# A change to a kernel

A Trainium2 kernel in raw Bass. Each change is traced through the code before it is run; then its result is given, and at the end why.

## The inputs

From the reference program:

~~~python
kernel_name = 'mk_cond_resid_d1_seqx_r2_8d1098'
_drawn_inputs = setup_inputs
def setup_inputs(seed: int=0):
    np.random.seed(seed)
    _w = jnp.asarray
    def _rec_inputs():
        import jax
        import jax.numpy as jnp
        _rk = jax.random.key(seed)
        x = -0.0003929 + 0.9999 * jax.random.normal(jax.random.fold_in(_rk, 1), (64, 128, 2048), jnp.float32)
        _lenS = 128 - jax.random.randint(jax.random.fold_in(_rk, 7), (64,), 0, max(1, 128 // 4) + 1, jnp.int32)
        _lenS2 = 128 - jax.random.randint(jax.random.fold_in(_rk, 8), (64,), 0, max(1, 128 // 4) + 1, jnp.int32)
        itok_B_8_3872 = jax.random.randint(jax.random.fold_in(_rk, 11), (64,), 8, 3873, jnp.int32)
        return (x, itok_B_8_3872)
    x, itok_B_8_3872 = _rec_inputs()
    def _L0_cond_setup():
        import math
        import jax, jax.numpy as jnp
        import numpy as np
        H, N, B, L = (128, 64, 16, 2048)
        DT_MIN, DT_MAX = (0.001, 0.1)
        def _get_kernel(log_dt, C, log_A_real, A_imag, length):
            Cc = C[..., 0] + 1j * C[..., 1]
            dt = jnp.exp(log_dt)
            A = -jnp.exp(log_A_real) + 1j * A_imag
            dtA = A * dt[:, None]
            P = dtA[:, :, None] * jnp.arange(length, dtype=jnp.float32)
            Cs = Cc * (jnp.exp(dtA) - 1.0) / A
            K = 2.0 * jnp.einsum('hn,hnl->hl', Cs, jnp.exp(P)).real
            return K
        key = jax.random.key(seed)
        ks = jax.random.split(key, 6)
        u = jax.random.normal(ks[0], (B, H, L), dtype=jnp.float32)
        length = jax.random.randint(ks[1], (B,), 0, L)
        log_dt = jax.random.uniform(ks[2], (H,), dtype=jnp.float32) * (math.log(DT_MAX) - math.log(DT_MIN)) + math.log(DT_MIN)
        C = jax.random.normal(ks[3], (H, N, 2), dtype=jnp.float32)
        log_A_real = jnp.log(0.5 * jnp.ones((H, N), dtype=jnp.float32))
        A_imag = math.pi * jnp.broadcast_to(jnp.arange(N, dtype=jnp.float32), (H, N))
        D = jax.random.normal(ks[4], (H,), dtype=jnp.float32)
        return {'u': u, 'length': length, 'log_dt': log_dt, 'C': C, 'log_A_real': log_A_real, 'A_imag': A_imag, 'D': D}
    _L0_cond_all = _L0_cond_setup()
    _L0_cond_in = {k: v for k, v in _L0_cond_all.items() if k in ('log_dt', 'C', 'log_A_real', 'A_imag', 'D')}
    del _L0_cond_all
    return {'x': x, 'itok_B_8_3872': itok_B_8_3872, 'L0_cond_log_dt': _L0_cond_in['log_dt'], 'L0_cond_C': _L0_cond_in['C'], 'L0_cond_log_A_real': _L0_cond_in['log_A_real'], 'L0_cond_A_imag': _L0_cond_in['A_imag'], 'L0_cond_D': _L0_cond_in['D']}
def setup_inputs(seed=0):
    import zlib
    import numpy as np
    out = dict(_drawn_inputs(seed))
    spreads = {'L0_cond_log_A_real': (-0.6931471824645996, 0.2)}
    factors = {}
    for name, (base, spread) in spreads.items():
        noise = np.random.default_rng([zlib.crc32(name.encode()), seed]).standard_normal(out[name].shape)
        drawn = base * np.exp(spread * noise) if base else spread * noise
        out[name] = jnp.asarray(drawn.astype(out[name].dtype))
    for name, factor in factors.items():
        out[name] = (out[name] * factor).astype(out[name].dtype)
    return out
~~~

## The kernel

This version passes the check below. Parts that the changes do not touch are left out, as marked.

~~~python
import math
from contextlib import ExitStack
import concourse.bass as bass
from concourse import mybir
ALU = mybir.AluOpType
ACT = mybir.ActivationFunctionType
F32 = mybir.dt.float32
F32R = mybir.dt.float32r
I32 = mybir.dt.int32
B, H, L, N = 64, 128, 2048, 64
P = 128
BLK = 128
CHUNK = 2 * BLK
HALF = L // 2
CPH = HALF // CHUNK
NC = 2 * CPH
SQ = 16
SLOTS = 6
GROUPS = H // SLOTS
KROW = 384
PAD = BLK - 1
POWERS = [2 ** k for k in range(11)]
# ... lines 23 to 37 stand in the diff
T_END = len(STEPS)
WARM_TABLES, WARM_LOOP, WARM_SCAN = 32, 18, 10
BY_VECTOR = [20, 21, 23, 26, 29, 31, 33]
def s4d_kernel(nc, x, length, log_dt, C, log_A_real, A_imag, D, out):
    ctx = ExitStack()
    with ctx:
        def sb(name, shape, dt=F32):
            return ctx.enter_context(nc.sbuf_tensor(name, shape, dt))
        def sem(name):
            return ctx.enter_context(nc.semaphore(name))
        krows = nc.dram_tensor("krows", [H, KROW], F32)
        prm = sb("prm", [P, 1 + N])
        cin = sb("cin", [P, 2 * N])
        aim = sb("aim", [P, N])
        dall = sb("dall", [P, H])
        dsel = sb("dsel", [P, 1])
        ilen = sb("ilen", [P, 1], I32)
        flen = sb("flen", [P, 1])
        ex0 = sb("ex0", [P, 1 + N])
        wide = sb("wide", [P, 3 * NPOW * N])
        em1 = sb("em1", [P, N])
# ... lines 59 to 68 stand in the diff
        B2 = sb("B2", [P, H, SQ])
        q1 = sb("q1", [P, NPOW * N])
# ... lines 71 to 91 stand in the diff
        flo = [sb(f"flo{i}", [P, CHUNK], F32R) for i in range(2)]
        traw = [sb(f"traw{i}", [P, CHUNK]) for i in range(2)]
        thi = [sb(f"thi{i}", [P, CHUNK], F32R) for i in range(2)]
        tlo = [sb(f"tlo{i}", [P, CHUNK], F32R) for i in range(2)]
        npn = NPOW * N
        def view(t, a=0):
            return t[:, a:a + npn].rearrange("p (k n) -> p k n", n=N)
        arg = view(q4)
        lre = view(lre_flat[:])
        NB = room[:].rearrange("p s t -> p (s t)").rearrange("p (i c n) -> p i c n", i=SQ, n=N)
        NX = xall[:, 3:SLOTS, :].rearrange("p s t -> p (s t)").rearrange("p (i c n) -> p i c n", i=SQ, n=N)
        w2_flat = W2[:].rearrange("p a h i -> p (a h i)")
        mag, sn, sh = (view(w2_flat, q * npn) for q in range(3))
        ang, lim = view(wide), view(wide, npn)
# ... lines 106 to 108 left out
        xt = [bank("xt_even"), bank("xt_odd")]
        vb = [bank(f"v{i}") for i in range(2)]
        yb = [[bank(f"y{i}{k}") for k in range(2)] for i in range(2)]
        pro = [vb[0], vb[1], yb[0][0], yb[0][1], yb[1][0], yb[1][1]]
        l1r, norm, g_re, g_im, t1, t2, t3 = (small[:, i, :] for i in range(7))
        ar, ai = ex0[:, 1:1 + N], aim[:]
        s_prm = sem("s_prm")
        s_ca = sem("s_ca")
        s_len = sem("s_len")
# ... lines 118 to 126 left out
        s_g = sem("s_g")
        s_nb = sem("s_nb")
        s_ny = sem("s_ny")
        s_nx = sem("s_nx")
        s_nxp = sem("s_nxp")
# ... lines 132 to 141 stand in the diff
        s_kz = sem("s_kz")
        s_kd = sem("s_kd")
        s_x = [sem(f"s_x{i}") for i in range(SLOTS)]
        s_out = [sem(f"s_out{i}") for i in range(SLOTS)]
        s_t = [sem(f"s_t{i}") for i in range(2)]
# ... lines 147 to 169 stand in the diff
            for j in range(SLOTS):
                body(0, j)
            with eng.Fori(1, GROUPS - 1) as g:
                for j in range(SLOTS):
                    body(g, j)
            for h in range((GROUPS - 1) * SLOTS, H):
                body(h // SLOTS, h % SLOTS)
        def e_bank(j):
            return yb[(j + 1) % 2][1][:, 0:2 * P]
        def on(g, j, d):
# ... lines 180 to 185 stand in the diff
            return slice(SQ // 2, SQ) if n == 0 else slice(0, SQ // 2)
        def level(eng, link, table, re, im, first, temps, k, lo=0, hi=N):
            m = 2 ** k
            old, new = slice(SQ - m, SQ), slice(SQ - 2 * m, SQ - m)
            c, s = (t[:, first + k, lo:hi].unsqueeze(1).broadcast_to([P, m, hi - lo]) for t in (lre, lim))
            rc, is_, rs, ic = (t[:, 0:(hi - lo) * m].rearrange("p (m n) -> p m n", m=m) for t in temps)
            eng.tensor_tensor(rc, table[:, old, re, lo:hi], c, ALU.mult)
            eng.tensor_tensor(is_, table[:, old, im, lo:hi], s, ALU.mult)
            eng.tensor_tensor(rs, table[:, old, re, lo:hi], s, ALU.mult)
            link(eng.tensor_tensor(ic, table[:, old, im, lo:hi], c, ALU.mult))
            eng.tensor_tensor(table[:, new, re, lo:hi], rc, is_, ALU.subtract)
            return eng.tensor_tensor(table[:, new, im, lo:hi], rs, ic, ALU.add)
        def minus(eng, table, n):
            return eng.tensor_scalar(table[:, half(n), 2, :], table[:, half(n), 0, :], -1.0, None, ALU.mult)
        def filled(eng, t):
            eng.wait_ge(s_fill[t % BANKS], t // BANKS + 1)
        def four(t):
            return pro[t % BANKS][:].rearrange("p (i h) -> p i h", h=H)
        def place(t):
# ... lines 205 to 207 left out
            whole = {"Y1": W1[:, 1], "Y2": W2[:, 1], "X1": W1[:, 0], "X2": W2[:, 0], "B1": B1[:], "B2": B2[:],
                     "bsel": bsel[:], "R": RV[:]}[table]
# ... lines 210 to 212 left out
        def _(sp):
            sp.dma_start(prm[:, 0:1], log_dt.rearrange("(h a) -> h a", a=1)).then_inc(s_prm, 16)
            sp.dma_start(prm[:, 1:1 + N], log_A_real).then_inc(s_prm, 16)
            sp.dma_start(cin[:], C.rearrange("h n c -> h (n c)")).then_inc(s_ca, 16)
            sp.dma_start(aim[:], A_imag).then_inc(s_ca, 16)
            sp.dma_start(dall[:], D.rearrange("(a h) -> a h", a=1).broadcast_to([P, H])).then_inc(s_len, 16)
            for f in range(2):
                sp.dma_start(ilen[f * B:(f + 1) * B, :], length.rearrange("(b a) -> b a", a=1)).then_inc(s_len, 16)
            def load_x(g, j):
                for f in range(2):
                    sp.dma_start(xs[j][f * B:(f + 1) * B, :].rearrange("p (m t) -> p m t", t=CHUNK),
                                 x_v[chan(g, j), f]).then_inc(s_x[j], 16)
# ... lines 225 to 229 left out
            def load_t(g, j):
                src = bass.AP(krows.ap().tensor, chan(g, j) * KROW, [[1, P], [1, CHUNK]])
                sp.dma_start(traw[j % 2][:], src).then_inc(s_t[j % 2], 16)
# ... lines 233 to 237 left out
            for c in range(8):
                dst = bass.AP(krows.ap().tensor, c * KROW, [[SQ, SQ], [8 * KROW, SQ], [1, SQ]])
                sp.dma_start(dst, ksb[c * SQ:(c + 1) * SQ, :, c * SQ:(c + 1) * SQ]).then_inc(s_kd, 16)
# ... lines 241 to 244 left out
            def slot(g, j):
                h = chan(g, j)
                if exists(g, j, 3):
                    if exists(g, j, -3):
                        sp.wait_ge(s_out[(j + 3) % SLOTS], 32 * on(g, j, 3)[0])
                    load_x(*on(g, j, 3))
                if exists(g, j, 2):
                    sp.wait_ge(s_intra, h + 1)
                    load_t(*on(g, j, 2))
                if exists(g, j, -1):
                    sp.wait_ge(s_pred, 2 * h)
                    store(*on(g, j, -1))
            filled(sp, T_END - 1)
            groups(sp, slot)
            last = ((H - 1) // SLOTS, (H - 1) % SLOTS)
            for part in range(2):
                sp.wait_ge(s_pred, 2 * H - 1 + part)
                store(*last, slice(part * CPH // 2, (part + 1) * CPH // 2))
            for j in range(SLOTS):
                sp.wait_ge(s_out[j], 32 * len(range(j, H, SLOTS)) + (32 if j == last[1] else 0))
        @block.gpsimd
        def _(pool):
            done = [0]
            def link(ins):
                done[0] += 1
                ins.then_inc(s_gp, 1)
                pool.wait_ge(s_gp, done[0])
            link(pool.memset(zpad[:], 0.0))
# ... lines 273 to 279 stand in the diff
            pool.wait_ge(s_ex0, 1)
            pool.wait_ge(s_ca, 16 * 2)
            c_re = cin[:].rearrange("p (n c) -> p c n", c=2)[:, 0, :]
            c_im = cin[:].rearrange("p (n c) -> p c n", c=2)[:, 1, :]
            pool.tensor_tensor(t1, ar, ar, ALU.mult)
            link(pool.tensor_tensor(t2, ai, ai, ALU.mult))
            pool.tensor_tensor(norm, t1, t2, ALU.add).then_inc(s_norm, 1)
            link(pool.tensor_tensor(t3, c_im, ai, ALU.mult))
            link(pool.tensor_tensor(g_re, c_re, ar, ALU.mult))
            link(pool.tensor_tensor(g_re, t3, g_re, ALU.subtract))
            link(pool.tensor_tensor(t3, c_im, ar, ALU.mult))
            link(pool.tensor_tensor(g_im, c_re, ai, ALU.mult))
            link(pool.tensor_tensor(g_im, g_im, t3, ALU.add))
            pool.wait_ge(s_norm, 2)
            pool.tensor_tensor(g_re, g_re, norm, ALU.mult).then_inc(s_g, 1)
            pool.tensor_tensor(g_im, g_im, norm, ALU.mult).then_inc(s_g, 1)
# ... lines 296 to 299 left out
            temps = [room_x[:, q * SQ // 2 * N:(q + 1) * SQ // 2 * N] for q in range(4)]
            link(level(pool, link, NB, 1, 2, 0, temps, 0))
            link(level(pool, link, NB, 1, 2, 0, temps, 1))
            level(pool, link, NB, 1, 2, 0, temps, 2).then_inc(s_nb, 1)
            pool.wait_ge(s_nb, 1)
            level(pool, link, NB, 1, 2, 0, temps, 3).then_inc(s_nb, 1)
            pool.wait_ge(s_nx, 1)
            part = SQ // 2 * (N - XSPLIT)
            temps = [wide[:, a:a + part] for a in (0, part, 2 * npn, 2 * npn + part)]
# ... lines 309 to 319 stand in the diff
                b2 = B2[:, h].unsqueeze(1).unsqueeze(1).broadcast_to([P, 2, SQ, SQ])
                if exists(g, j, -1):
# ... lines 322 to 350 stand in the diff
            act.activation(sh.rearrange("p k n -> p (k n)"), flat, ACT.Sin, scale=0.5).then_inc(s_sin, 1)
            act.wait_ge(s_lam, 1)
            copy(NX[:, SQ - 1, 0, :], lre[:, 0, :])
            copy(NX[:, SQ - 1, 1, :], lim[:, 0, :]).then_inc(s_xini, 1)
            def outer(n):
                act.wait_ge(s_nb, n + 1)
                copy(NB[:, half(n), 0, :], NB[:, half(n), 1, :]).then_inc(s_bdup, 1)
                copy(NB[:, half(n), 3, :], NB[:, half(n), 2, :]).then_inc(s_bdup, 1)
            def take(first, last):
                for t in range(first, last + 1):
                    if t not in BY_VECTOR:
                        filled(act, t)
                        copy(place(t), four(t)).then_inc(s_free[t % BANKS], 1)
            take(0, 1)
# ... lines 365 to 382 stand in the diff
                    act.wait_ge(s_y, 2 * chan(g, j) - 2)
                copy(fhi[j % 2][:], pf[j % 2][:, 1, ::-1]).then_inc(s_fhi, 1)
# ... lines 385 to 417 stand in the diff
        def _(dve):
            done = [0]
            def link(ins):
                done[0] += 1
                ins.then_inc(s_dve, 1)
# ... lines 423 to 431 stand in the diff
            ROUND = 1.5 * 2.0 ** 23
            def reduced(step, k, r, src):
                if step == 0:
                    return dve.tensor_scalar(r, src, -87.0, 87.0, ALU.max, ALU.min)
                if step == 1:
                    return dve.tensor_scalar(k, r, LOG2E, ROUND, ALU.mult, ALU.add)
                if step == 2:
                    return dve.tensor_scalar(k, k, ROUND, None, ALU.subtract)
                part = LN2A if step == 3 else LN2B
                return dve.scalar_tensor_tensor(out=r, in0=k, scalar=-part, in1=r, op0=ALU.mult, op1=ALU.add)
            def series(q, k, r, two_k):
                dve.tensor_scalar(two_k.bitcast(I32), k, 127.0, float(2 ** 23), ALU.add, ALU.mult)
                link(dve.tensor_scalar(q, r, 1.0 / math.factorial(7), None, ALU.mult))
                for d in range(6, 0, -1):
                    link(dve.scalar_tensor_tensor(out=q, in0=q, scalar=1.0 / math.factorial(d), in1=r,
                                                  op0=ALU.add, op1=ALU.mult))
            def times_two_k(dst, q, two_k):
                return dve.scalar_tensor_tensor(out=dst, in0=q, scalar=1.0, in1=two_k, op0=ALU.add, op1=ALU.mult)
            def combine(lo, hi):
                m, s, f, re, im, t = (v[:, lo:hi, :] for v in (mag, sh, sn, lre, lim, view(q1)))
                link(dve.scalar_tensor_tensor(out=t, in0=s, scalar=-2.0, in1=s, op0=ALU.mult, op1=ALU.mult))
                dve.tensor_tensor(im, m, f, ALU.mult)
                link(dve.tensor_tensor(t, m, t, ALU.mult))
                dve.tensor_tensor(re, m, t, ALU.add).then_inc(s_lam, 1)
            dve.wait_ge(s_prm, 16 * 2)
            k, r, q = whole[:, 0:1 + N], q2[:, 0:1 + N], q3[:, 0:1 + N]
# ... lines 458 to 464 left out
            dve.tensor_scalar(arg[:, 0, :], ex0[:, 1:1 + N], dt, -1.0, ALU.mult, ALU.mult).then_inc(s_arg, 1)
            link(dve.tensor_scalar(ang[:, 0, :], aim[:], dt, None, ALU.mult))
# ... lines 467 to 485 left out
            k, r, q, src = whole[:, 0:n], q2[:, 0:n], q3[:, 0:n], arg[:, 0:len(POWERS[::2]), :].rearrange("p k n -> p (k n)")
# ... lines 487 to 496 left out
            link(times_two_k(mag[:, 0:NPOW:2, :], q.rearrange("p (k n) -> p k n", n=N),
                             k.rearrange("p (k n) -> p k n", n=N)))
            dve.tensor_scalar(norm, norm, 2.0, None, ALU.mult).then_inc(s_norm, 1)
            link(dve.tensor_tensor(mag[:, 1:NPOW:2, :], mag[:, 0:NPOW - 1:2, :], mag[:, 0:NPOW - 1:2, :], ALU.mult))
            dve.wait_ge(s_sin, 1)
            combine(0, R_POW)
            link(dve.tensor_tensor(q[:, 0:N], q[:, 0:N], k[:, 0:N], ALU.mult))
            link(dve.scalar_tensor_tensor(out=em1[:], in0=k[:, 0:N], scalar=-1.0, in1=q[:, 0:N],
                                          op0=ALU.add, op1=ALU.add))
            dve.wait_ge(s_lam, 1)
            l1i = lim[:, 0, :]
            dve.wait_ge(s_g, 2)
            dve.tensor_tensor(t1, l1i, g_im, ALU.mult)
            dve.tensor_tensor(t3, l1i, g_re, ALU.mult)
            link(dve.tensor_tensor(l1r, em1[:], q1[:, 0:N], ALU.add))
            dve.tensor_tensor(t2, l1r, g_re, ALU.mult)
            link(dve.tensor_tensor(l1r, l1r, g_im, ALU.mult))
            dve.tensor_tensor(NY[:, SQ - 1, 1, :], t2, t1, ALU.add)
            link(dve.tensor_tensor(NY[:, SQ - 1, 0, :], t3, l1r, ALU.subtract))
            temps = [q1, q2, q3, q4]
            link(level(dve, link, NY, 1, 0, A_POW, temps, 0))
            link(level(dve, link, NY, 1, 0, A_POW, temps, 1))
            level(dve, link, NY, 1, 0, A_POW, temps, 2).then_inc(s_ny, 1)
            dve.wait_ge(s_ny, 1)
            minus(dve, NY, 0).then_inc(s_yneg, 1)
            level(dve, link, NY, 1, 0, A_POW, temps, 3).then_inc(s_ny, 1)
            dve.wait_ge(s_ny, 2)
            minus(dve, NY, 1).then_inc(s_yneg, 1)
            combine(R_POW, NPOW)
            dve.wait_ge(s_xini, 1)
            link(level(dve, link, NX, 0, 1, A_POW, temps, 0))
            link(level(dve, link, NX, 0, 1, A_POW, temps, 1))
            level(dve, link, NX, 0, 1, A_POW, temps, 2).then_inc(s_nx, 1)
# ... lines 530 to 540 stand in the diff
            dve.wait_ge(s_len, 48)
            dve.wait_ge(s_pool0, 1)
            dve.tensor_copy(flen[:], ilen[:])
            link(dve.tensor_reduce(dsel[:], ident[:, SQ - 1:P:SQ], mybir.AxisListType.X, ALU.add))
            link(dve.tensor_scalar(dall[:], dall[:], 1.0, dsel[:, 0:1], ALU.add, ALU.mult))
            def take(t):
                filled(dve, t)
                dve.tensor_copy(place(t), four(t)).then_inc(s_free[t % BANKS], 1)
            k0 = ksb[:].rearrange("p g (c i) -> p g c i", i=SQ)[:, :, :, SQ - 1]
            for t in BY_VECTOR:
                take(t)
                if t == T_K + 2:
                    for k in range(T_K, T_K + 4):
# ... lines 554 to 608 stand in the diff
                dve.wait_ge(s_y, 2 * H - 1 + part)
                choose((H - 1) // SLOTS, (H - 1) % SLOTS, part)
        @block.tensor
        def _(pe):
            pe.wait_ge(s_pool0, 1)
            def keep_warm(n, bank):
                for _ in range(n):
# ... lines 616 to 621 stand in the diff
                mm.then_inc(s_tr, 1)
            def turn_e(g, j):
                pe.wait_ge(s_pf, chan(g, j) + 1)
                if exists(g, j, -3):
                    pe.wait_ge(s_pred, 2 * chan(g, j) - 4)
                pe.transpose(e_bank(j)[:, 0:P], pf[j % 2][:, 0, 0:P], ident[:])
                pe.transpose(e_bank(j)[:, P:2 * P], pf[j % 2][:, 0, P:2 * P], ident[:]).then_inc(s_et, 1)
            def three(o, a_hi, a_lo, b_hi, b_lo, start, stop):
                pe.matmul(o, a_hi, b_hi, start=start, stop=False, skip_group_check=True)
                pe.matmul(o, a_hi, b_lo, start=False, stop=False, skip_group_check=True)
# ... lines 632 to 658 stand in the diff
                k, b = j % 2, slice(c * P, (c + 1) * P)
                if c == 0:
# ... lines 661 to 672 stand in the diff
            def from_state(g, j, c):
# ... lines 674 to 680 stand in the diff
            def slot(g, j):
                here, one, two = (g, j), on(g, j, 1), on(g, j, 2)
# ... lines 683 to 730 stand in the diff
                for t in range(first, last + 1):
                    name, i = STEPS[t]
                    if t >= BANKS:
# ... lines 734 to 740 stand in the diff
                        mm = pe.transpose(pro[t % BANKS][:, r * P:(r + 1) * P], src.rearrange("p c n -> p (c n)"),
                                          ident[:])
                    mm.then_inc(s_fill[t % BANKS], 1)
            turn_x(0, 0, 0)
            turn_x(0, 0, 1)
            pe.wait_ge(s_lam, 1)
            keep_warm(WARM_TABLES, pro[BANKS - 1])
# ... lines 748 to 761 left out
            for t in (T_BSEL - 1, T_BSEL):
                pe.wait_ge(s_free[t % BANKS], t // BANKS + 1)
            for g in range(H // 8):
                t = T_K + g // 4
                if g % 4 == 0:
                    pe.wait_ge(s_free[t % BANKS], t // BANKS)
                mm = pe.matmul(pro[t % BANKS][:, (g % 4) * P:(g % 4 + 1) * P],
                               W1[:, 1, 8 * g:8 * g + 8, :].rearrange("p c i -> p (c i)"),
                               bsel[:, 8 * g:8 * g + 8, :].rearrange("p c i -> p (c i)"), start=True, stop=True)
                if g % 4 == 3:
# ... lines 772 to 778 stand in the diff
            keep_warm(WARM_LOOP, vb[1])
            turn_e(0, 0)
            slot(-1, SLOTS - 1)
            groups(pe, slot)
# ... lines 783 to 798 left out
~~~

## The check

Each version is built for the chip and then run in the instruction-level simulator with its race detector on. The run must end, and the outputs must be finite and agree with the reference within bounds. A version can fail by a data race, a semaphore race, a deadlock, NaN or inf, wrong values, a read of memory that it has not written, or a refusal by the build. The simulator fills memory that was never written with NaN and refuses most reads of bytes that still belong to an earlier tile.

## Change 1, to the kernel above

~~~diff
--- before.py
+++ after.py
@@ -23,15 +23,14 @@
 NPOW = len(POWERS)
 R_POW = POWERS.index(CHUNK)
 A_POW = POWERS.index(SQ)
-ZCOLS = [(1, 7), (2, 6), (3, 5), (5, 8)]
-HOPS = [(1, 7, 1), (1, 6, 2), (0, 4, 4)]
+EVERY = (NC - 1) * B
 XSPLIT = 40
 BANKS = 6
 STEPS = [("Y1", 8), ("Y1", 12), ("bsel", 8), ("bsel", 12), ("Y1", 0), ("Y1", 4),
          ("B1", 8), ("B1", 12), ("B2", 8), ("B2", 12), ("Y2", 0), ("Y2", 4), ("Y2", 8), ("Y2", 12),
          ("bsel", 0), ("bsel", 4), ("X1", 8), ("X2", 8), ("X1", 12), ("X2", 12),
          ("B1", 0), ("B1", 4), ("B2", 0), ("B2", 4), ("K", 0), ("K", 4), ("K", 8), ("K", 12),
-         ("X1", 0), ("X2", 0), ("X1", 4), ("X2", 4), ("R", 0), ("R", 4), ("R", 8)]
+         ("X1", 0), ("X2", 0), ("X1", 4), ("X2", 4), ("R", 0), ("R", 4)]
 T_BSEL = STEPS.index(("bsel", 4))
 T_K = STEPS.index(("K", 0))
 T_R = STEPS.index(("R", 0))
@@ -59,10 +58,9 @@
         small = sb("small", [P, 7, N])
         lre_flat = sb("lre", [P, NPOW * N])
         NY = sb("NY", [P, SQ, 3, N])
-        NR = sb("NR", [P, 3, 2, 3, N])
+        NR = sb("NR", [P, 3, 4, N])
         ksb = sb("ksb", [P, SQ, P])
         ident = sb("ident", [P, P])
-        dmask = sb("dmask", [P, N])
         W1 = sb("W1", [P, 2, H, SQ])
         W2 = sb("W2", [P, 2, H, SQ])
         B1 = sb("B1", [P, H, SQ])
@@ -71,21 +69,24 @@
         q2 = sb("q2", [P, NPOW * N])
         q3 = sb("q3", [P, NPOW * N])
         q4 = sb("q4", [P, NPOW * N])
-        RV = sb("RV", [P, H, 12])
+        RV = sb("RV", [P, H, 8])
         bsel = sb("bsel", [P, H, SQ])
         zpad = sb("zpad", [P, PAD])
         mask = sb("mask", [P, HALF], I32)
         xall = sb("xall", [P, SLOTS, HALF])
         xs = [xall[:, i, :] for i in range(SLOTS)]
         room = sb("room", [P, 8, NC * B])
-        uhi = [[sb(f"uhi{i}{p}", [P, NC * B], F32R) for p in range(2)] for i in range(2)]
-        ulo = [[sb(f"ulo{i}{p}", [P, NC * B], F32R) for p in range(2)] for i in range(2)]
-        uod = [sb("uod0", [P, NC * B]), room[:, 4]]
+        uhi = [sb(f"uhi{i}", [P, NC * B], F32R) for i in range(3)]
+        ulo = [sb(f"ulo{i}", [P, NC * B], F32R) for i in range(3)]
+        uod = [sb("uod0", [P, NC * B]), room[:, 4], sb("uod2", [P, NC * B])]
+        zf = [room[:, i] for i in range(2)]
+        turned = [room[:, 2 + i, 0:EVERY].rearrange("p (j b) -> p j b", b=B) for i in range(2)]
+        mid = [sb(f"mid{i}", [P, 3, B]) for i in range(2)]
         zhi = [sb(f"zhi{i}", [P, NC * B], F32R) for i in range(2)]
         zlo = [sb(f"zlo{i}", [P, NC * B], F32R) for i in range(2)]
-        ehi = [sb(f"ehi{i}", [P, 2 * P], F32R) for i in range(2)]
-        elo = [sb(f"elo{i}", [P, 2 * P], F32R) for i in range(2)]
-        rot = [sb(f"rot{i}", [P, 12, N], F32R) for i in range(2)]
+        ehi = [sb(f"ehi{i}", [P, P], F32R) for i in range(2)]
+        elo = [sb(f"elo{i}", [P, P], F32R) for i in range(2)]
+        eod = [sb(f"eod{i}", [P, P]) for i in range(2)]
         tw1, tw2 = (room[:, i].rearrange("p (a b c) -> p a b c", a=2, b=SQ) for i in (5, 6))
         pf = [sb("pf0", [P, 2, CHUNK]), room[:, 7].rearrange("p (a q) -> p a q", a=2)]
         fhi = [sb(f"fhi{i}", [P, CHUNK], F32R) for i in range(2)]
@@ -132,10 +133,9 @@
         s_yneg = sem("s_yneg")
         s_xneg = sem("s_xneg")
         s_bdup = sem("s_bdup")
-        s_rlo = sem("s_rlo")
         s_fill = [sem(f"s_fill{b}") for b in range(BANKS)]
         s_free = [sem(f"s_free{b}") for b in range(BANKS)]
-        s_rhi = sem("s_rhi")
+        s_rot = sem("s_rot")
         s_kfin = sem("s_kfin")
         s_xini = sem("s_xini")
         s_gpa = sem("s_gpa")
@@ -147,23 +147,33 @@
         s_tr = sem("s_tr")
         s_et = sem("s_et")
         s_in = sem("s_in")
-        s_l = sem("s_l")
+        s_turn1 = sem("s_turn1")
+        s_mid1 = sem("s_mid1")
+        s_pairs = sem("s_pairs")
+        s_turn2 = sem("s_turn2")
+        s_mid2 = sem("s_mid2")
+        s_fours = sem("s_fours")
+        s_mid3 = sem("s_mid3")
+        s_evens = sem("s_evens")
+        s_turn4 = sem("s_turn4")
+        s_mid4 = sem("s_mid4")
+        s_states = sem("s_states")
         s_intra = sem("s_intra")
         s_y = sem("s_y")
-        s_uhi = [sem(f"s_uhi{p}") for p in range(2)]
-        s_ulo = [sem(f"s_ulo{p}") for p in range(2)]
+        s_uhi = sem("s_uhi")
+        s_ulo = sem("s_ulo")
         s_uod = sem("s_uod")
         s_zhi = sem("s_zhi")
         s_zlo = sem("s_zlo")
         s_ehi = sem("s_ehi")
         s_elo = sem("s_elo")
+        s_eod = sem("s_eod")
         s_fhi = sem("s_fhi")
         s_flo = sem("s_flo")
         s_thi = sem("s_thi")
         s_tlo = sem("s_tlo")
         s_pred = sem("s_pred")
         s_pf = sem("s_pf")
-        s_r = sem("s_r")
         x_v = x.rearrange("b h (m f t) -> h f b m t", f=2, t=CHUNK)
         o_v = out.rearrange("b h (m f t) -> h f b m t", f=2, t=CHUNK)
         def groups(eng, body):
@@ -180,6 +190,8 @@
             return g + (j + d) // SLOTS, (j + d) % SLOTS
         def chan(g, j):
             return g * SLOTS + j
+        def chunks(t):
+            return t[:, 0:NC * B].rearrange("p (c b) -> p c b", b=B)
         def exists(g, j, d):
             return not isinstance(g, int) or 0 <= chan(g, j) + d < H
         def half(n):
@@ -273,7 +285,6 @@
             link(pool.memset(ident[:], 0.0))
             link(pool.affine_select(out=ident[:], in_=ident[:], compare_op=ALU.not_equal, fill=1.0, base=0,
                                     pattern=[[-1, P]], channel_multiplier=1))
-            link(pool.tensor_tensor(dmask[:], ident[:, 0:N], ident[:, N:2 * N], ALU.add))
             link(pool.iota(mask[0:B, :], pattern=[[2 * CHUNK, CPH], [1, CHUNK]], base=0, channel_multiplier=0))
             link(pool.iota(mask[B:P, :], pattern=[[2 * CHUNK, CPH], [1, CHUNK]], base=CHUNK, channel_multiplier=0))
             pool.engine_nop().then_inc(s_pool0, 1)
@@ -309,11 +320,18 @@
             level(pool, link, NX, 0, 1, A_POW, temps, 3, XSPLIT, N).then_inc(s_nxp, 1)
             for t in range(T_R - BANKS, T_R):
                 pool.wait_ge(s_free[t % BANKS], t // BANKS + 1)
+            def f_low(g, j):
+                pool.wait_ge(s_fhi, chan(g, j) + 1)
+                if exists(g, j, -2):
+                    pool.wait_ge(s_y, 2 * chan(g, j) - 2)
+                pool.tensor_tensor(flo[j % 2][:], pf[j % 2][:, 1, ::-1], fhi[j % 2][:].bitcast(F32),
+                                   ALU.subtract).then_inc(s_flo, 1)
+            def t_low(g, j):
+                pool.wait_ge(s_thi, chan(g, j) + 1)
+                pool.tensor_tensor(tlo[j % 2][:], traw[j % 2][:, ::-1], thi[j % 2][:].bitcast(F32),
+                                   ALU.subtract).then_inc(s_tlo, 1)
             def channel(g, j):
                 h, k = chan(g, j), j % 2
-                if exists(g, j, -2):
-                    pool.wait_ge(s_et, h - 1)
-                    pool.wait_ge(s_flo, h - 1)
                 w1 = W1[:, :, h].unsqueeze(3).broadcast_to([P, 2, SQ, SQ])
                 w2 = W2[:, :, h].unsqueeze(3).broadcast_to([P, 2, SQ, SQ])
                 b1 = B1[:, h].unsqueeze(1).unsqueeze(1).broadcast_to([P, 2, SQ, SQ])
@@ -322,29 +340,34 @@
                     pool.wait_ge(s_pf, h)
                 pool.tensor_tensor(tw1[:], w1, b1, ALU.mult).then_inc(s_gpa, 1)
                 pool.tensor_tensor(tw2[:], w2, b2, ALU.mult).then_inc(s_gpa, 1)
+                if exists(g, j, -2):
+                    f_low(*on(g, j, -2))
+                    pool.wait_ge(s_et, h - 1)
+                    pool.wait_ge(s_flo, h - 1)
                 pool.wait_ge(s_gpa, 2 * h + 2)
                 pool.tensor_tensor(pf[k][:], tw1[:].rearrange("p a b c -> p a (b c)"),
                                    tw2[:].rearrange("p a b c -> p a (b c)"), ALU.subtract).then_inc(s_pf, 1)
                 if exists(g, j, -2):
-                    pool.wait_ge(s_l, 3 * h - 3)
-                if not exists(g, j, -1):
-                    for t in range(T_R, T_END):
-                        pool.wait_ge(s_free[t % BANKS], t // BANKS + 1)
-                pool.tensor_tensor(rot[k][:], dmask[:].unsqueeze(1).broadcast_to([P, 12, N]),
-                                   RV[:, h].unsqueeze(2).broadcast_to([P, 12, N]), ALU.mult).then_inc(s_r, 1)
+                    t_low(*on(g, j, -2))
             groups(pool, channel)
+            for h in (H - 2, H - 1):
+                f_low(h // SLOTS, h % SLOTS)
+                t_low(h // SLOTS, h % SLOTS)
         @block.scalar
         def _(act):
             def copy(dst, src):
                 return act.activation(dst, src, ACT.Copy)
-            def x_high(g, j, par):
-                act.wait_ge(s_tr, 2 * chan(g, j) + 1 + par)
-                copy(uhi[j % 2][par][:], xt[par][:]).then_inc(s_uhi[par], 1)
+            def x_high(g, j):
+                act.wait_ge(s_tr, 2 * chan(g, j) + 1)
+                copy(uhi[j % 3][:], xt[0][:]).then_inc(s_uhi, 1)
+            def x_odd(g, j):
+                act.wait_ge(s_tr, 2 * chan(g, j) + 2)
+                copy(uod[j % 3][:], xt[1][:]).then_inc(s_uod, 1)
             act.wait_ge(s_arg, 1)
             for k in range(1, len(POWERS[::2])):
                 act.activation(arg[:, k, :], arg[:, 0, :], ACT.Copy, scale=float(POWERS[2 * k])).then_inc(s_arg, 1)
-            x_high(0, 0, 0)
-            x_high(0, 0, 1)
+            x_high(0, 0)
+            x_odd(0, 0)
             act.wait_ge(s_ang, 1)
             flat = ang.rearrange("p k n -> p (k n)")
             act.activation(sn.rearrange("p k n -> p (k n)"), flat, ACT.Sin)
@@ -365,18 +388,18 @@
             outer(0)
             take(2, 3)
             act.wait_ge(s_lam, 2)
-            copy(NR[:, :, 0, 0, :].bitcast(F32R), lim[:, R_POW:, :]).then_inc(s_rhi, 1)
-            copy(NR[:, :, 0, 1, :].bitcast(F32R), lre[:, R_POW:, :]).then_inc(s_rhi, 1)
-            act.activation(NR[:, :, 0, 2, :].bitcast(F32R), lim[:, R_POW:, :], ACT.Copy, scale=-1.0).then_inc(s_rhi, 1)
+            copy(NR[:, :, 0, :], lre[:, R_POW:, :]).then_inc(s_rot, 1)
+            copy(NR[:, :, 1, :], lre[:, R_POW:, :]).then_inc(s_rot, 1)
+            act.activation(NR[:, :, 2, :], lim[:, R_POW:, :], ACT.Copy, scale=-1.0).then_inc(s_rot, 1)
+            copy(NR[:, :, 3, :], lim[:, R_POW:, :]).then_inc(s_rot, 1)
             take(4, 13)
             outer(1)
             take(14, T_END - 1)
-            def x_odd(g, j):
-                act.wait_ge(s_ulo[1], chan(g, j) + 1)
-                copy(uod[j % 2][:], xt[1][:]).then_inc(s_uod, 1)
             def e_high(g, j):
                 act.wait_ge(s_et, chan(g, j) + 1)
-                copy(ehi[j % 2][:], e_bank(j)).then_inc(s_ehi, 1)
+                copy(ehi[j % 2][:], e_bank(j)[:, 0:P]).then_inc(s_ehi, 1)
+            def e_odd(g, j):
+                copy(eod[j % 2][:], e_bank(j)[:, P:2 * P]).then_inc(s_eod, 1)
             def f_high(g, j):
                 act.wait_ge(s_pf, chan(g, j) + 1)
                 if exists(g, j, -2):
@@ -385,33 +408,44 @@
             def t_high(g, j):
                 act.wait_ge(s_t[j % 2], 16 * (chan(g, 0) // 2 + j // 2 + 1))
                 copy(thi[j % 2][:], traw[j % 2][:, ::-1]).then_inc(s_thi, 1)
-            def z_high(g, j, level):
-                h = chan(g, j)
-                if level:
-                    act.wait_ge(s_l, 3 * h + level)
-                else:
-                    act.wait_ge(s_in, h + 1)
-                a, b = (B * c for c in ZCOLS[level])
-                copy(zhi[j % 2][:, a:b], vb[j % 2][:, a:b]).then_inc(s_zhi, 1)
+            def turned_halves(dst, src):
+                copy(dst[0:N], src[N:P])
+                return copy(dst[N:P], src[0:N])
+            def turn_odds(g, j):
+                act.wait_ge(s_in, chan(g, j) + 1)
+                v = chunks(vb[j % 2])
+                copy(chunks(zf[j % 2])[:, 1], v[:, 1])
+                turned_halves(turned[j % 2][:, 0:3], v[:, 1:6:2]).then_inc(s_turn1, 1)
+            def turn_pairs(g, j):
+                act.wait_ge(s_pairs, chan(g, j) + 1)
+                turned_halves(turned[j % 2][:, 3:5], chunks(zf[j % 2])[:, 2:5:2]).then_inc(s_turn2, 1)
+            def turn_evens(g, j):
+                act.wait_ge(s_evens, chan(g, j) + 1)
+                turned_halves(turned[j % 2][:, 0:3], chunks(zf[j % 2])[:, 2:7:2]).then_inc(s_turn4, 1)
+            def z_high(g, j):
+                act.wait_ge(s_states, chan(g, j) + 1)
+                copy(zhi[j % 2][:, B:], zf[j % 2][:, B:]).then_inc(s_zhi, 1)
             def slot(g, j):
-                one, two = on(g, j, 1), on(g, j, 2)
-                has1, has2 = exists(g, j, 1), exists(g, j, 2)
+                here, one, two = (g, j), on(g, j, 1), on(g, j, 2)
+                has0, has1, has2 = exists(g, j, 0), exists(g, j, 1), exists(g, j, 2)
+                if has0:
+                    turn_evens(*here)
                 if has1:
                     f_high(*one)
-                    x_odd(*one)
-                    z_high(*one, 0)
+                    turn_odds(*one)
                     t_high(*one)
-                    z_high(*one, 1)
+                if has0:
+                    z_high(*here)
                 if has2:
+                    x_high(*two)
                     e_high(*two)
+                    e_odd(*two)
                 if has1:
-                    z_high(*one, 2)
+                    turn_pairs(*one)
                 if has2:
-                    x_high(*two, 0)
-                    x_high(*two, 1)
-                if has1:
-                    z_high(*one, 3)
+                    x_odd(*two)
             e_high(0, 0)
+            e_odd(0, 0)
             slot(-1, SLOTS - 1)
             groups(act, slot)
         @block.vector
@@ -423,9 +457,9 @@
                 dve.wait_ge(s_dve, done[0])
             def less(dst, src, high):
                 return dve.tensor_tensor(dst, src, high.bitcast(F32), ALU.subtract)
-            def x_low(g, j, par):
-                dve.wait_ge(s_uhi[par], chan(g, j) + 1)
-                less(ulo[j % 2][par][:], xt[par][:], uhi[j % 2][par][:]).then_inc(s_ulo[par], 1)
+            def x_low(g, j):
+                dve.wait_ge(s_uhi, chan(g, j) + 1)
+                less(ulo[j % 3][:], xt[0][:], uhi[j % 3][:]).then_inc(s_ulo, 1)
             LOG2E = 1.0 / math.log(2.0)
             LN2A = 0.693359375
             LN2B = math.log(2.0) - LN2A
@@ -530,11 +564,6 @@
             dve.wait_ge(s_nx, 1)
             minus(dve, NX, 0).then_inc(s_xneg, 1)
             level(dve, link, NX, 0, 1, A_POW, temps, 3, 0, XSPLIT).then_inc(s_nx, 1)
-            dve.wait_ge(s_rhi, 3)
-            for plane, src in ((0, lim), (1, lre)):
-                dve.tensor_tensor(NR[:, :, 1, plane, :], src[:, R_POW:, :], NR[:, :, 0, plane, :],
-                                  ALU.subtract).then_inc(s_rlo, 1)
-            dve.tensor_tensor(NR[:, :, 1, 2, :], NR[:, :, 0, 0, :], lim[:, R_POW:, :], ALU.subtract).then_inc(s_rlo, 1)
             dve.wait_ge(s_nx, 2)
             dve.wait_ge(s_nxp, 1)
             minus(dve, NX, 1).then_inc(s_xneg, 1)
@@ -554,55 +583,69 @@
                         dve.wait_ge(s_free[k % BANKS], k // BANKS + 1)
                     dve.tensor_tensor(k0, k0, dall[:].rearrange("p (g c) -> p g c", c=8),
                                       ALU.add).then_inc(s_kfin, 1)
-            x_low(0, 0, 0)
-            x_low(0, 0, 1)
+            x_low(0, 0)
             for k in range(2):
                 dve.memset(zhi[k][:, 0:B].bitcast(F32), 0.0)
                 dve.memset(zlo[k][:, 0:B].bitcast(F32), 0.0)
             link(dve.tensor_scalar(mask[:], mask[:], flen[:, 0:1], None, ALU.is_lt))
             def e_low(g, j):
                 dve.wait_ge(s_ehi, chan(g, j) + 1)
-                less(elo[j % 2][:], e_bank(j), ehi[j % 2][:]).then_inc(s_elo, 1)
-            def f_low(g, j):
-                dve.wait_ge(s_fhi, chan(g, j) + 1)
-                less(flo[j % 2][:], pf[j % 2][:, 1, ::-1], fhi[j % 2][:]).then_inc(s_flo, 1)
-            def t_low(g, j):
-                dve.wait_ge(s_thi, chan(g, j) + 1)
-                less(tlo[j % 2][:], traw[j % 2][:, ::-1], thi[j % 2][:]).then_inc(s_tlo, 1)
-            def z_low(g, j, level):
-                a, b = (B * c for c in ZCOLS[level])
-                dve.wait_ge(s_zhi, 4 * chan(g, j) + level + 1)
-                less(zlo[j % 2][:, a:b], vb[j % 2][:, a:b], zhi[j % 2][:, a:b]).then_inc(s_zlo, 1)
+                less(elo[j % 2][:], e_bank(j)[:, 0:P], ehi[j % 2][:]).then_inc(s_elo, 1)
             def choose(g, j, part):
                 a = part * 512
+                dve.wait_ge(s_len, 48)
                 dve.copy_predicated(xs[j][:, a:a + 512], mask[:, a:a + 512], yb[j % 2][part][:]).then_inc(s_pred, 1)
+            def times(out, src, h, k, other):
+                return dve.scalar_tensor_tensor(out=out, in0=src, scalar=RV[:, h, k:k + 1], in1=other,
+                                                op0=ALU.mult, op1=ALU.add)
+            def pairs(g, j):
+                h, v, z, m, w = chan(g, j), chunks(vb[j % 2]), chunks(zf[j % 2]), mid[j % 2], turned[j % 2]
+                dve.wait_ge(s_turn1, h + 1)
+                times(m[:], w[:, 0:3], h, 1, v[:, 2:7:2]).then_inc(s_mid1, 1)
+                dve.wait_ge(s_mid1, h + 1)
+                times(z[:, 2:7:2], v[:, 1:6:2], h, 0, m[:]).then_inc(s_pairs, 1)
+            def fours(g, j):
+                h, z, m, w = chan(g, j), chunks(zf[j % 2]), mid[j % 2], turned[j % 2]
+                dve.wait_ge(s_turn2, h + 1)
+                times(m[:, 0:2], w[:, 3:5], h, 3, z[:, 4:7:2]).then_inc(s_mid2, 1)
+                dve.wait_ge(s_mid2, h + 1)
+                times(z[:, 6:3:-2], z[:, 4:1:-2], h, 2, m[:, 1::-1]).then_inc(s_fours, 1)
+                dve.wait_ge(s_fours, h + 1)
+                times(m[:, 2], w[:, 3], h, 5, z[:, 6]).then_inc(s_mid3, 1)
+                dve.wait_ge(s_mid3, h + 1)
+                times(z[:, 6], z[:, 2], h, 4, m[:, 2]).then_inc(s_evens, 1)
+            def odds(g, j):
+                h, v, z, m, w = chan(g, j), chunks(vb[j % 2]), chunks(zf[j % 2]), mid[j % 2], turned[j % 2]
+                dve.wait_ge(s_turn4, h + 1)
+                times(m[:], w[:, 0:3], h, 1, v[:, 3:8:2]).then_inc(s_mid4, 1)
+                dve.wait_ge(s_mid4, h + 1)
+                times(z[:, 3:8:2], z[:, 2:7:2], h, 0, m[:]).then_inc(s_states, 1)
+            def z_low(g, j):
+                dve.wait_ge(s_zhi, chan(g, j) + 1)
+                less(zlo[j % 2][:, B:], zf[j % 2][:, B:], zhi[j % 2][:, B:]).then_inc(s_zlo, 1)
             def slot(g, j):
                 h = chan(g, j)
-                one, two, back = on(g, j, 1), on(g, j, 2), on(g, j, -1)
-                has1, has2, hasb = exists(g, j, 1), exists(g, j, 2), exists(g, j, -1)
+                here, one, two, back = (g, j), on(g, j, 1), on(g, j, 2), on(g, j, -1)
+                has0, has1, has2, hasb = exists(g, j, 0), exists(g, j, 1), exists(g, j, 2), exists(g, j, -1)
                 if hasb:
+                    dve.wait_ge(s_y, 2 * h - 1)
+                    choose(*back, 0)
                     dve.wait_ge(s_y, 2 * h)
+                    choose(*back, 1)
+                if has0:
+                    odds(*here)
                 if has1:
-                    f_low(*one)
-                if hasb:
-                    choose(*back, 0)
-                if has1:
-                    z_low(*one, 0)
-                if hasb:
-                    choose(*back, 1)
-                if has1:
-                    t_low(*one)
-                    z_low(*one, 1)
+                    pairs(*one)
+                if has0:
+                    z_low(*here)
                 if has2:
+                    x_low(*two)
                     e_low(*two)
                 if has1:
-                    z_low(*one, 2)
-                if has2:
-                    x_low(*two, 0)
-                    x_low(*two, 1)
-                if has1:
-                    z_low(*one, 3)
+                    fours(*one)
             e_low(0, 0)
+            for t in range(T_R, T_END):
+                dve.wait_ge(s_free[t % BANKS], t // BANKS + 1)
             slot(-1, SLOTS - 1)
             groups(dve, slot)
             for part in range(2):
@@ -616,6 +659,8 @@
                     pe.transpose(bank[:, 0:P], ident[:], ident[:])
             def turn_x(g, j, par):
                 pe.wait_ge(s_x[j], 32 * (g + 1))
+                if exists(g, j, -1):
+                    pe.wait_ge(s_uod if par else s_ulo, chan(g, j))
                 for c in range(CPH):
                     b = 2 * c + par
                     mm = pe.transpose(xt[par][:, c * P:(c + 1) * P], xs[j][:, b * BLK:(b + 1) * BLK], ident[:])
@@ -632,27 +677,18 @@
                 return pe.matmul(o, a_lo, b_hi, start=False, stop=stop, skip_group_check=True)
             def chunk_sums(g, j):
                 h, k = chan(g, j), j % 2
-                cols = slice(0, (NC - 1) * B)
+                cols = slice(0, EVERY)
+                v = vb[k][:, B:NC * B]
+                pe.wait_ge(s_uhi, h + 1)
                 pe.wait_ge(s_elo, h + 1)
+                pe.wait_ge(s_ulo, h + 1)
                 if exists(g, j, -2):
-                    pe.wait_ge(s_zlo, 4 * h - 4)
-                for par in range(2):
-                    pe.wait_ge(s_ulo[par], h + 1)
-                    e = slice(par * P, (par + 1) * P)
-                    mm = three(vb[k][:, B:NC * B], ehi[k][:, e], elo[k][:, e], uhi[k][par][:, cols],
-                               ulo[k][par][:, cols], par == 0, False)
-                mm.then_inc(s_in, 1)
-            def hop(g, j, level):
-                h, k = chan(g, j), j % 2
-                if level == 0:
-                    pe.wait_ge(s_r, h + 1)
-                pe.wait_ge(s_zlo, 4 * h + level + 1)
-                a, b, by = HOPS[level]
-                w = [rot[k][:, 4 * level + 2 * i:4 * level + 2 * i + 2, :].rearrange("p c n -> p (c n)")
-                     for i in range(2)]
-                cols = slice(B * a, B * b)
-                three(vb[k][:, B * (a + by):B * (b + by)], w[0], w[1], zhi[k][:, cols], zlo[k][:, cols], False,
-                      level == 2).then_inc(s_l, 1)
+                    pe.wait_ge(s_mid4, h - 1)
+                three(v, ehi[k][:], elo[k][:], uhi[j % 3][:, cols], ulo[j % 3][:, cols], True, False)
+                pe.wait_ge(s_eod, h + 1)
+                pe.wait_ge(s_uod, h + 1)
+                pe.matmul(v, eod[k][:], uod[j % 3][:, cols], start=False, stop=True,
+                          skip_group_check=True).then_inc(s_in, 1)
             def y_cols(g, j, c):
                 return yb[j % 2][c // 2][:, (c % 2) * CHUNK:(c % 2 + 1) * CHUNK]
             def toep_even(g, j, c):
@@ -661,12 +697,10 @@
                     pe.wait_ge(s_tlo, chan(g, j) + 1)
                     if exists(g, j, -2):
                         pe.wait_ge(s_pred, 2 * chan(g, j) - 2)
-                three(y_cols(g, j, c), uhi[k][0][:, b], ulo[k][0][:, b], thi[k][:], tlo[k][:], c % 2 == 0, False)
+                three(y_cols(g, j, c), uhi[j % 3][:, b], ulo[j % 3][:, b], thi[k][:], tlo[k][:], c % 2 == 0, False)
             def toep_odd(g, j, c):
                 k, b = j % 2, slice(c * P, (c + 1) * P)
-                if c == 0:
-                    pe.wait_ge(s_uod, chan(g, j) + 1)
-                mm = pe.matmul(y_cols(g, j, c)[:, BLK:2 * BLK], uod[k][:, b], traw[k][:, :BLK - 1:-1], start=False,
+                mm = pe.matmul(y_cols(g, j, c)[:, BLK:2 * BLK], uod[j % 3][:, b], traw[k][:, :BLK - 1:-1], start=False,
                                stop=False, skip_group_check=True)
                 if c == CPH - 1:
                     mm.then_inc(s_intra, 1)
@@ -674,7 +708,7 @@
                 k, b = j % 2, slice(c * P, (c + 1) * P)
                 if c == 0:
                     pe.wait_ge(s_flo, chan(g, j) + 1)
-                    pe.wait_ge(s_zlo, 4 * chan(g, j) + 4)
+                    pe.wait_ge(s_zlo, chan(g, j) + 1)
                 mm = three(y_cols(g, j, c), zhi[k][:, b], zlo[k][:, b], fhi[k][:], flo[k][:], False, c % 2 == 1)
                 if c % 2:
                     mm.then_inc(s_y, 1)
@@ -683,48 +717,21 @@
                 has0, has1, has2 = exists(g, j, 0), exists(g, j, 1), exists(g, j, 2)
                 if has1:
                     chunk_sums(*one)
-                if not has0:
-                    keep_warm(WARM_SCAN, vb[1])
-                if has0 and exists(g, j, -1):
-                    toep_even(*here, 0)
-                    toep_odd(*here, 0)
-                    toep_even(*here, 1)
-                    toep_odd(*here, 1)
-                    toep_even(*here, 2)
-                if has0 and not exists(g, j, -1):
-                    toep_even(*here, 3)
-                if has1:
-                    hop(*one, 0)
-                if has0 and exists(g, j, -1):
-                    toep_odd(*here, 2)
-                    toep_even(*here, 3)
+                if has2:
+                    turn_x(*two, 0)
+                    turn_x(*two, 1)
                 if has0:
-                    toep_odd(*here, 3)
+                    for c in range(2):
+                        toep_even(*here, c)
+                        toep_odd(*here, c)
                 if has2:
                     turn_e(*two)
-                    turn_x(*two, 0)
-                if not has0:
-                    toep_even(*one, 0)
-                    toep_odd(*one, 0)
-                if has1:
-                    hop(*one, 1)
-                if has2:
-                    turn_x(*two, 1)
-                if not has0:
-                    toep_even(*one, 1)
-                    toep_odd(*one, 1)
                 if has0:
-                    from_state(*here, 0)
-                    from_state(*here, 1)
-                if has1:
-                    hop(*one, 2)
-                if not has0:
-                    pe.wait_ge(s_elo, chan(*two) + 1)
-                    toep_even(*one, 2)
-                    toep_odd(*one, 2)
-                if has0:
-                    from_state(*here, 2)
-                    from_state(*here, 3)
+                    for c in range(2, CPH):
+                        toep_even(*here, c)
+                        toep_odd(*here, c)
+                    for c in range(CPH):
+                        from_state(*here, c)
             natural = {"Y1": (NY, 1), "Y2": (NY, 0), "X1": (NX, 0), "X2": (NX, 1), "B1": (NB, 0), "B2": (NB, 2),
                        "bsel": (NB, 1)}
             def turn(first, last):
@@ -734,7 +741,8 @@
                         pe.wait_ge(s_free[t % BANKS], t // BANKS)
                     for r in range(4):
                         if name == "R":
-                            src = NR[:, i // 4, r // 2, 1 - r % 2:3 - r % 2, :]
+                            n = min(i + r, 5)
+                            src = NR[:, n // 2, 2 * (n % 2):2 * (n % 2) + 2, :]
                         else:
                             table, plane = natural[name]
                             src = table[:, i + r, plane:plane + 2, :]
@@ -772,7 +780,7 @@
                     mm.then_inc(s_fill[t % BANKS], 1)
             pe.wait_ge(s_xneg, 2)
             turn(T_K + 4, T_R - 1)
-            pe.wait_ge(s_rlo, 3)
+            pe.wait_ge(s_rot, 4)
             turn(T_R, T_END - 1)
             for t in range(T_END - BANKS, T_END):
                 pe.wait_ge(s_free[t % BANKS], t // BANKS + 1)
~~~

### Trace

1. Hunks in order.
 - Constants: `ZCOLS` and `HOPS` go, `EVERY` = 448 comes, and `STEPS` loses ("R", 8).
 - Buffers: `NR` becomes [P,3,4,N], `RV` [P,H,8]; `dmask` and `rot` go. `uhi`/`ulo`/`uod` get three slots. `zf`, `turned`, `mid`, `eod` are new; `ehi`/`elo` are halved.
 - Semaphores: per-hop ones go; `s_turn1` to `s_states`, `s_rot`, `s_eod` come.
 - Pool: `f_low` and `t_low` move here, and `rot` goes.
 - ACT: `NR` copies, `turn_odds`, `turn_pairs`, `turn_evens`, `e_odd`, one `z_high`.
 - DVE: `pairs`, `fours`, `odds`, one `z_low`, split `choose`.
 - PE: `turn_x` waits, `chunk_sums` on mixed operands, no `hop`, a new slot order, R sources.

2. Space per partition. Growth: `mid` 1536, `eod` 1024, `uod2` 2048 bytes. Shrinkage: `rot` 6144, `uhi`/`ulo` 4096, `ehi`/`elo` 2048, `RV` 2048, `NR` 1536, `dmask` 256. The total falls.

3. `STEPS` now counts 6+8+6+8+6 = 34, so T_K = 24, T_R = 32, T_END = 34. `BY_VECTOR` ends at 33, which still exists: DVE takes 33 and ACT takes 32. The closing PE waits cover t = 28..33, which are banks 4,5,0,1,2,3, so all six. `filled(sp, 33)` asks `s_fill[3]` ≥ 6, met by t = 3,9,15,21,27,33. `place` is partly left out; `RV` with 8 columns fits groups at 0 and 4.

4. Is the rotation the same? `n = min(i + r, 5)` gives 0,1,2,3 and then 4,5,5,5, so nothing outside `NR` is indexed. Column 2q holds (re, re), column 2q+1 holds (-im, im) for powers 256, 512, 1024. Old `rot` gave top = re·top − im·bottom and bottom = im·top + re·bottom. The new form multiplies the state by re and the half-swapped state by (-im, im), which matches. `pe.wait_ge(s_rot, 4)` covers all four `NR` copies.

5. The scan, with z1 = v1. `pairs` makes z2, z4, z6 = v2+r·v1, v4+r·v3, v6+r·v5. `fours` uses `z[:, 6:3:-2]` = (6,4), `z[:, 4:1:-2]` = (4,2) and `m[:, 1::-1]` = (1,0): z6 += r²·z4, z4 += r²·z2. Slot 4 is read before it is overwritten in that order. Then z6 += r⁴·z2 with columns 4 and 5. `odds` makes z3, z5, z7 from z2, z4, z6. The recurrence is complete.

6. Same-engine reads in that scan: each dependent DVE step has a wait (`s_mid1`, `s_mid2`, `s_fours`, `s_mid3`, `s_mid4`). Each `times` has at most one PSUM tensor, `v`, and the other input in SBUF. All DVE operands start at partition 0, so there is no quadrant mismatch. `turned_halves` moves 64 partitions on ACT between starts 64 and 0.

7. Does `room` still hold `NB` when `zf` or `turned` is first written? ACT first writes after `s_in` ≥ 1, and `chunk_sums(0)` sits on PE after every B and bsel transpose. `uod[1]` is written after `s_tr` for channel 1, also later. `uod[0]`, written early, has its own storage.

8. Three-slot reuse: `x_high` of channel h writes the slot of h−3 after `s_tr` 2h+1. `turn_x(h)` is in PE slot h−2, behind all of slot h−3, and the Trainium skill states that matmuls complete in program order. `xt` reuse is held by `s_ulo` and `s_uod` ≥ h. The removed `s_uod` wait of `toep_odd` is supplied by `chunk_sums` of the same channel.

9. `vb[k]` reuse: `chunk_sums(h)` waits `s_mid4` ≥ h−1, which is the last read of v in channel h−2; `turn_odds` and `pairs` precede it through `s_turn1`, `s_pairs`, `s_evens`. `zf[k]` of h+2 starts after `s_in` h+3, which follows `from_state(h)` and its `s_zlo` ≥ h+1, so `z_low(h)` has finished. `zhi`/`zlo` close by the same chain; columns 0:B keep their zero memset.

10. Pool: `f_low(h−2)` precedes `pf[k]`'s overwrite, with `s_flo` ≥ h−1 and `s_et` ≥ h−1. `flo` reuse waits `s_y` ≥ 2(h−2)−2, channels up to h−4. `tlo` reuse follows through `load_t`'s `s_intra`. The loop covers channels 0..125, and the tail covers 126 and 127. The dropped wait for R steps moved to DVE, which now reads `RV`: `for t in range(T_R, T_END)`.

11. Deadlock at a middle slot h−1. PE `chunk_sums(h)` needs slot h−2 work from ACT and DVE. ACT `turn_evens(h−1)` needs `fours(h−1)` of DVE slot h−2. DVE `odds` → ACT `z_high` → DVE `z_low`; ACT `turn_odds` → DVE `pairs` → ACT `turn_pairs` → DVE `fours`. The orders agree: ACT reaches `z_high` before `x_high` and `turn_pairs`, DVE reaches `pairs` before `z_low`. `s_tlo(h−1)` needs Pool channel h+1, which needs `f_high(h−1)` and `t_high(h−1)` from ACT slot h−2. In slot −1 no step waits on a later one; in slot 127 only `odds`, `z_high`, `z_low` and y remain.

12. `e_bank`: `turn_e(s+2)` waits `s_pred` ≥ 2s, and the bank is rewritten by `toep_even(s+1, 2)` after `chunk_sums(s+2)` waited `s_elo` and `s_eod`. But do `e_odd` and `e_low` meet? After `s_ehi`, ACT reads columns P:2P and DVE reads 0:P of one bank, and no wait separates them. These are two reads, so no value can be changed in program terms. The Trainium skill does say that ScalarE-read against VectorE-read on one bank and quadrant collides on silicon. The old `x_odd` waited on `s_ulo[1]`, which avoided just such a pair. Whether the check's detector counts read against read is not shown, so this stays open.

13. Operands: `scalar=RV[:, h, k:k + 1]` uses a loop-dependent offset as a [P,1] scalar. The Trainium skill does not forbid a register-held address, and other operands already use h. Pool writing F32R is no novelty, since `rot` was such an output. The fp32 `eod`×`uod` matmul joins an open group as `toep_odd` does, in full precision.

14. Weighing: values, waits and reuse close. The riskiest new access is `e_odd` beside `e_low` in one bank; the later bank rewrite is closed by `pe.wait_ge(s_eod, h + 1)` and `s_elo`, leaving only unordered reads. Second is the dynamic scalar pointer. The forecast is a pass, with a bank conflict as the main alternative.

Verdict before the run: it passes the check (chance of passing: 66 in 100).

### Result

The version failed with a data race.

~~~text
PsumBankConflict: PSUM bank conflict (core 0): DVE READ(y11) and the earlier Activation READ(y11) both use PSUM bank 7, partitions 0-31, and nothing orders them: the earlier instruction is Activation instruction #48 and engine DVE is only synchronized with Activation instructions through #47.
Prior Instruction I-935 : ACT Activation out=[dt.float32@eod0_set:[[128, 128], [1, 128]]] in=[dt.float32@y11_set+128:[[512, 128], [1, 128]], 0, 1, 0] func=ActivationFunctionType.Copy  update:S[s_eod]++1
Current Instruction I-1731 : DVE TensorTensor wait:S[s_ehi]>=1 out=[dt.float32r@elo0_set:[[128, 128], [1, 128]]] in=[dt.float32@y11_set:[[512, 128], [1, 128]], dt.float32@ehi0_set:[[128, 128], [1, 128]]] op=AluOpType.subtract  update:S[s_elo]++1
~~~

## Trying a fix

Step 12 found this pair and left it open: Activation #48 is `e_odd` reading `y11` into `eod0`; DVE's `e_low` waited only `s_ehi` >= 1, so it is ordered through #47. A DVE wait on `s_eod` supplies the order in every slot.

~~~diff
--- before.py
+++ after.py
@@ -591,4 +591,5 @@
             def e_low(g, j):
                 dve.wait_ge(s_ehi, chan(g, j) + 1)
+                dve.wait_ge(s_eod, chan(g, j) + 1)
                 less(elo[j % 2][:], e_bank(j)[:, 0:P], ehi[j % 2][:]).then_inc(s_elo, 1)
             def choose(g, j, part):
~~~

`e_odd` raises `s_eod` once per channel, straight after `e_high` and with no wait of its own, so the added wait orders both bank reads and closes no cycle. Space and counts stay the same. The other shared banks are ordered: `xt[0]` by `s_uhi` and `s_ulo`, `vb` by `s_turn1` and `s_mid4`. A fault hidden behind this early stop, in the scan or in Pool's new order, is the remaining risk. Chance of passing: 86 in 100.

The patched version passed the check.

The run confirms that the `s_eod` wait ends the report and that no second fault was hidden behind it in the check; the patched version was not run on a chip. The patch cures the fault, and gives up only the overlap of `e_low` with `e_odd`, which was the fault itself. The wait on `s_ehi` stays, though `s_eod` now covers it, since `e_odd` follows `e_high` on the same engine.

## Why change 1 failed

The rule, from the Trainium skill's page "PSUM — Partial Sum Buffer", goes by bank and quadrant: a ScalarE read and a VectorE read conflict even at disjoint columns. Before the change `e_high` read both halves of `e_bank` in one copy, so `s_ehi` covered ACT's whole use of the bank.

On silicon, reads that do overlap raise `PSUM_COLLISION`, and colliding readers mostly get wrong data.

The trace in hindsight. Step 12 found the exact pair and then let it go: "These are two reads, so no value can be changed in program terms." That does not clear the pair, because the page named above says that colliding readers mostly get wrong data. Whether the detector counts read against read was indeed not shown by the check as printed. The page names reads against reads, though, which was reason enough to count the pair as a fault. The step's own remark on the old `x_odd` and `s_ulo[1]` was a further sign that ACT and DVE reads of one bank had been kept apart.

Step 14 then weighed this as "leaving only unordered reads" and forecast a pass. The `s_eod` and `s_elo` waits that it named order the later PE write, not the two readers.

The "only" of step 11 for slot 127 leaves out `turn_evens` of channel 127 and `choose` of channel 126. Both wait only on work of slot 126 or earlier, so the argument against a deadlock stands.

The deciding counts hold on recount: the byte changes of step 2, and the 34 steps and `s_fill[3]` ≥ 6 of step 3. The loop-dependent scalar offset of step 13 remains in the patched version and passed there.

To carry over. When a change splits one engine's access to a PSUM bank into two instructions, check that every other engine's access to the same bank and quadrant is ordered against both, so that a later one waits on the last of them; even two reads, by ScalarE and VectorE, conflict there at disjoint columns.
